# A change to a kernel

A Trainium2 kernel in raw Bass. Each change is traced through the code before it is run; then its result is given, and at the end why.

## The inputs

From the reference program:

~~~python
kernel_name = 'mk_xattn_ffn_d1_seqx_r8_256f14'
~~~

The reference program's inputs, by name, type and shape:

~~~text
x: float32 [8, 128, 256]
ctx_2048: float32 [8, 128, 256]
mask_BxS2_bk0: bool [8, 128]
L0_ffn_wa: float32 [256, 16]
L0_ffn_rg: float32 [16, 256, 128]
L0_ffn_rgb: float32 [16, 128]
L0_ffn_rw1: float32 [16, 256, 128]
L0_ffn_rb1: float32 [16, 128]
L0_ffn_rw2: float32 [16, 128, 256]
L0_ffn_rb2: float32 [16, 256]
L0_ffn_sg: float32 [2, 256, 128]
L0_ffn_sgb: float32 [2, 128]
L0_ffn_sw1: float32 [2, 256, 128]
L0_ffn_sb1: float32 [2, 128]
L0_ffn_sw2: float32 [2, 128, 256]
L0_ffn_sb2: float32 [2, 256]
~~~

## The kernel

This version passes the check below. Parts that the changes do not touch are left out, as marked.

~~~python
from contextlib import ExitStack
import concourse.bass as bass
from concourse import mybir
P = 128
F32 = mybir.dt.float32
U8 = mybir.dt.uint8
I32 = mybir.dt.int32
U32 = mybir.dt.uint32
BF16 = mybir.dt.bfloat16
ALU = mybir.AluOpType
ACT = mybir.ActivationFunctionType
AX = mybir.AxisListType
PE = mybir.EngineType.PE
DVE = mybir.EngineType.DVE
EPS = 1e-5
NEG = -1e30
def xattn_moe(nc, x, ctx_mem, mask, wa, rg, rgb, rw1, rb1, rw2, rb2, sg, sgb, sw1, sb1, sw2, sb2, out):
    T, S, D = x.shape
    E, _, F = rg.shape
    SH = sg.shape[0]
    EA = E + SH
    KC = D // P
    HALF = T * P // 2
    SCALE = float(D) ** -0.5
    GROUPS = ((0, 2), (2, 5), (5, T))
    ROUTED_TOGETHER = ((0, 4), (4, 6), (6, T))
    K = 2
    RANKS_READ = 10
    CONSTS = 6
    ROUTED_LOADS = 5 * E // 4 + 2
    XM_BANK = (0, 1, 7, 6)
    PROBS_BANK = (0, 1, 7)
    PROBS_COPIED_BY = ((0, 2, 4, 5, 6, 7), (1, 3))
    GATE_BANK = ((5, 1), (0, 2))
    UP_BANK = ((6, 3), (5, 1))
    DOWN_BANK = (2, 3, 4, 7)
    TURNED_BANK = (4, 7)
    HN_BANK = (0, 1, 7)
    NT = K * T + E - 1
    TILE_NOS = -(-NT // 4) * 4
    RING = 4
    LAST_LAG = 3
    PEELED = 7
    SLOT_RING = 6
    UNROLL = 12
    TURNS = (NT - PEELED) // UNROLL
    assert NT == PEELED + UNROLL * TURNS and UNROLL % RING == 0 and UNROLL % SLOT_RING == 0
    assert S == P and F == P and D == 2 * P and SH == 2 and E % 2 == 0
    stack = ExitStack()
    with stack:
        def sb(name, shape, dt=F32):
            return stack.enter_context(nc.sbuf_tensor(name, shape, dt))
        def sem(name):
            return stack.enter_context(nc.semaphore(name))
        bank = [stack.enter_context(nc.psum_tensor(f"bank{i}", [P, 512], F32)) for i in range(8)]
        ident = sb("ident", [P, P])
        power = sb("power", [P, T])
        ones_row = sb("ones_row", [1, P], BF16)
        zeros = sb("zeros", [P, P])
        expert_no = sb("expert_no", [P, T, E])
        xs = sb("xs", [P, T, D])
        mem = sb("mem", [P, T, D])
        mask_row = sb("mask_row", [1, T * P], U8)
        wa_sb = sb("wa_sb", [P, KC, E])
        bias_rows = sb("bias_rows", [2 * EA, F])
        b2_rows = sb("b2_rows", [EA, D])
        shut_row = sb("shut_row", [1, T * P], BF16)
        stats = sb("stats", [P, T, 6])
        mean_var = sb("mean_var", [P, T, 2])
        var_eps = sb("var_eps", [P, T])
        exp_scale = sb("exp_scale", [P, T])
        neg_scale = sb("neg_scale", [P, T])
        rows = sb("rows", [P, K, T, D + 2])
        share = rows[:, :, :, D + 1:D + 2]
        hn = rows[:, 0, :, 0:D]
        rows_dest = rows[:, :, :, :].bitcast(U32)[:, :, :, D:D + 1]
        xc = rows[:, 1, :, 0:D]
        xm_t = sb("xm_t", [P, T, 4, P])
        row_max = sb("row_max", [P, T])
        neg_max = sb("neg_max", [P, T])
        probs = sb("probs", [P, T, P])
        prob_sum = sb("prob_sum", [P, T])
        prob_inv = sb("prob_inv", [P, T])
        prob_scale = sb("prob_scale", [P, T])
        probs_t = sb("probs_t", [P, T, P])
        acc = sb("acc", [P, T, D])
        stats2 = sb("stats2", [P, T, 6])
        mean_var2 = sb("mean_var2", [P, T, 2])
        var_eps2 = sb("var_eps2", [P, T])
        rstd2 = sb("rstd2", [P, T])
        shift2 = sb("shift2", [P, T])
# ... lines 92 to 106 left out
        before = sb("before", [P, P], BF16)
# ... lines 108 to 124 left out
        w_d = sb("w_d", [P, E, D])
        bias_gu = sb("bias_gu", [P, E, 2 * F])
        slots_in = sb("slots_in", [P, SLOT_RING, D + 2])
        slots_t = sb("slots_t", [P, 2, KC, P])
# ... lines 129 to 134 left out
        slots_dram = nc.dram_tensor("slots_dram", [NT * P, D + 2], F32).ap()
        results_dram = nc.dram_tensor("results_dram", [K * T * P, D], F32).ap()
# ... lines 137 to 149 left out
        w_in = [sem("w_in0"), sem("w_in1")]
        out_done = sem("out_done")
        shut_made = sem("shut_made")
        stat_made = sem("stat_made")
        aggr_made = sem("aggr_made")
        xc_made = sem("xc_made")
        scale1_made = sem("scale1_made")
        scale1_negated = sem("scale1_negated")
        sum_bounded = sem("sum_bounded")
        xm_turned = sem("xm_turned")
        xm_copied = sem("xm_copied")
        scores_made = sem("scores_made")
        max_made = sem("max_made")
        neg_made = sem("neg_made")
        probs_made = sem("probs_made")
        probs_turned = sem("probs_turned")
        probs_copied = [sem("probs_copied_by_act"), sem("probs_copied_by_dve")]
        inv_made = sem("inv_made")
        scale_made = sem("scale_made")
        read_made = sem("read_made")
        h_made = sem("h_made")
        stat2_made = sem("stat2_made")
        aggr2_made = sem("aggr2_made")
        rstd2_made = sem("rstd2_made")
        shift2_made = sem("shift2_made")
        hn_made = [sem("hn_made_even"), sem("hn_made_odd")]
        hn_turned = sem("hn_turned")
        hn_copied = sem("hn_copied")
        logits_made = sem("logits_made")
        best_made = sem("best_made")
        best_no_made = sem("best_no_made")
        route = sem("route")
        gate_exp = sem("gate_exp")
        combine_made = sem("combine_made")
        combine_turned = sem("combine_turned")
        combine_copied = sem("combine_copied")
        bias_turned = sem("bias_turned")
        bias_copied = sem("bias_copied")
        hn_added = sem("hn_added")
        empty_made = sem("empty_made")
        dest_copied = sem("dest_copied")
        pool_waited = sem("pool_waited")
        rows_made = sem("rows_made")
        share_made = sem("share_made")
        slots_cleared = sem("slots_cleared")
        routed_in = sem("routed_in")
        taken_made = sem("taken_made")
        ranks_made = sem("ranks_made")
        slot_made = sem("slot_made")
        tile_expert_made = sem("tile_expert_made")
        slots_sent = sem("slots_sent")
        slots_read = [sem(f"slots_read{j}") for j in range(SLOT_RING)]
        slots_turned = sem("slots_turned")
        slots_copied = sem("slots_copied")
        r_up_made = sem("r_up_made")
        r_biased = sem("r_biased")
        r_gelu_made = sem("r_gelu_made")
        r_y_made = sem("r_y_made")
        r_y_turned = sem("r_y_turned")
        r_y_copied = sem("r_y_copied")
        r_down_made = sem("r_down_made")
        r_out_copied = sem("r_out_copied")
        r_out_sent = [sem(f"r_out_sent{j}") for j in range(RING)]
        picked_in = [[sem(f"picked_in{t}_{k}") for k in range(K)] for t in range(0, T, 2)]
        picked_added = sem("picked_added")
        gate_made = sem("gate_made")
        up_made = sem("up_made")
        gelu_made = sem("gelu_made")
        y_made = sem("y_made")
        first_down_made = sem("first_down_made")
        shared_made = sem("shared_made")
        down_added = sem("down_added")
        block = stack.enter_context(nc.Block())
        def experts_of(engine, n, a, b):
            a, b = a // 4 * 4, -(-b // 4) * 4
            _, values = nc.values_load_multi_w_load_instructions(
                tile_expert[0:1, bass.ds(UNROLL * n + a, b - a)], engines=(engine,), min_val=0, max_val=E - 1,
                skip_runtime_bounds_check_because="tile_expert is a minimum with E - 1 of counts")
            return dict(zip(range(a, b), values))
        def logits_bank(t):
            return bank[2 + [a <= t < b for a, b in ROUTED_TOGETHER].index(True)]
        @block.sync
        def _(sp):
            for g, (a, b) in enumerate(GROUPS):
                sp.dma_start(xs[:, a:b, :], x[a:b].rearrange("t p d -> p t d")).then_inc(x_in[g], 16)
                sp.dma_start(mem[:, a:b, :], ctx_mem[a:b].rearrange("t p d -> p t d")).then_inc(mem_in[g], 16)
                if g == 0:
                    sp.dma_start(mask_row[:, :], mask.rearrange("(o t) m -> o (t m)", o=1)).then_inc(mask_in, 16)
            sp.dma_start(wa_sb[:, :, :], wa.rearrange("(c p) e -> p c e", p=P)).then_inc(small_in, 16)
            for row, src in ((0, rgb), (E, sgb), (EA, rb1), (EA + E, sb1)):
                sp.dma_start(bias_rows[row:row + src.shape[0], :], src).then_inc(small_in, 16)
            sp.dma_start(b2_rows[0:E, :], rb2).then_inc(small_in, 16)
            sp.dma_start(b2_rows[E:EA, :], sb2).then_inc(small_in, 16)
            def load_expert(j, g, w1, w2):
                sp.dma_start(wg[:, j, :, :], g.rearrange("o (c p) f -> p (o c) f", p=P)).then_inc(w_in[j], 16)
                sp.dma_start(wu[:, j, :, :], w1.rearrange("o (c p) f -> p (o c) f", p=P)).then_inc(w_in[j], 16)
                sp.dma_start(wd[:, j, :], w2.rearrange("o f d -> f (o d)")).then_inc(w_in[j], 16)
            for j in range(SH):
                load_expert(j, sg[j:j + 1], sw1[j:j + 1], sw2[j:j + 1])
            sp.wait_ge(empty_made, 3)
            sp.dma_start(slots_dram.rearrange("(i p) d -> p i d", p=P),
                         empty[:, :].rearrange("p (o d) -> p o d", o=1).broadcast_to([P, NT, D + 2])
                         ).then_inc(slots_cleared, 16)
            for e in range(0, E, 4):
                for c in range(KC):
                    sp.dma_start(w_gu[:, c, e:e + 4, 0:F],
                                 rg[e:e + 4, c * P:(c + 1) * P, :].rearrange("e p f -> p e f")).then_inc(routed_in, 16)
                    sp.dma_start(w_gu[:, c, e:e + 4, F:2 * F],
                                 rw1[e:e + 4, c * P:(c + 1) * P, :].rearrange("e p f -> p e f")).then_inc(routed_in, 16)
                sp.dma_start(w_d[:, e:e + 4, :], rw2[e:e + 4].rearrange("e f d -> f e d")).then_inc(routed_in, 16)
            for half, src in enumerate((rgb, rb1)):
                sp.dma_start(bias_gu[:, :, half * F:(half + 1) * F],
                             src.rearrange("(o e) f -> o e f", o=1).broadcast_to([P, E, F])).then_inc(routed_in, 16)
            def read_slots(n, c):
                t = UNROLL * n + c
                sp.dma_start(slots_in[:, c % SLOT_RING, :],
                             slots_dram[bass.ds(t * P, P), :]).then_inc(slots_read[c % SLOT_RING], 16)
            sp.wait_ge(slots_sent, 16 * K * T)
            for c in range(SLOT_RING):
                read_slots(0, c)
            turns, rest = divmod(NT - SLOT_RING, UNROLL)
            with sp.Fori(0, turns) as n:
                for c in range(SLOT_RING, SLOT_RING + UNROLL):
                    sp.wait_ge(r_y_made, UNROLL * n + c - SLOT_RING + 1)
                    sp.wait_ge(dest_copied, UNROLL * n + c - SLOT_RING + 1)
                    read_slots(n, c)
            for c in range(NT - rest, NT):
                sp.wait_ge(r_y_made, c - SLOT_RING + 1)
                sp.wait_ge(dest_copied, c - SLOT_RING + 1)
                read_slots(0, c)
            for j in range(RING):
                sp.wait_ge(r_out_sent[j], 16 * len(range(j, NT, RING)))
            for t in range(0, T, 2):
                for k in range(K):
                    sp.dma_start(picked[:, k, t:t + 2, :],
                                 results_dram[(k * T + t) * P:(k * T + t + 2) * P, :].rearrange("(t p) d -> p t d", p=P)
                                 ).then_inc(picked_in[t // 2][k], 16)
            for t in range(0, T, 2):
                sp.wait_ge(picked_added, K * (t + 2))
                sp.dma_start(out[t:t + 2].rearrange("t p d -> p t d"), acc[:, t:t + 2, :]).then_inc(out_done, 16)
            sp.wait_ge(out_done, 16 * T // 2)
        @block.gpsimd
        def _(pool):
            pool.memset(ident[:, :], 0.0).then_inc(ident_made, 1)
            pool.wait_ge(ident_made, 1)
            pool.affine_select(out=ident[:, :], in_=ident[:, :], compare_op=ALU.not_equal, fill=1.0, base=0,
                               pattern=[[-1, P]], channel_multiplier=1).then_inc(ident_made, 1)
            pool.memset(power[:, :], -0.5).then_inc(power_made, 1)
            pool.memset(ones_row[:, :], 1.0).then_inc(ones_made, 1)
            pool.memset(empty[:, 0:D], 0.0).then_inc(empty_made, 1)
            pool.memset(empty[:, :].bitcast(U32)[:, D:D + 1], K * T * P).then_inc(empty_made, 1)
            pool.memset(empty[:, D + 1:D + 2], 0.0).then_inc(empty_made, 1)
            pool.wait_ge(power_made, 1)
            def inverse_deviation(mv, ve, rs, mv_sem, ve_sem, rs_sem, a, b, by):
                pool.wait_ge(mv_sem, b)
                pool.tensor_scalar(ve[:, a:b], mv[:, a:b, 1], EPS, by, ALU.add, ALU.mult).then_inc(ve_sem, 1)
                pool.wait_ge(ve_sem, b // 2)
                pool.tensor_tensor(rs[:, a:b], ve[:, a:b], power[:, a:b], ALU.pow).then_inc(rs_sem, 1)
            for t in range(0, T, 2):
                inverse_deviation(mean_var, var_eps, exp_scale, aggr_made, eps_made, scale1_made, t, t + 2, float(D))
                pool.wait_ge(scale1_made, t // 2 + 1)
                pool.tensor_scalar(neg_scale[:, t:t + 2], exp_scale[:, t:t + 2], -1.0, None,
                                   ALU.mult).then_inc(scale1_negated, 1)
            pool.iota(expert_no[:, :, :], pattern=[[0, T], [1, E]], base=0, channel_multiplier=0,
                      allow_small_or_imprecise_dtypes=True).then_inc(consts, 1)
            pool.memset(combine[:, :, E:EA], 1.0).then_inc(consts, 1)
            pool.memset(ones[:, :], 1.0).then_inc(consts, 1)
            pool.wait_ge(consts, 3)
            pool.affine_select(out=before[:, :], in_=ones[:, :], compare_op=ALU.is_gt, fill=0.0, base=0,
                               pattern=[[1, P]], channel_multiplier=-1).then_inc(consts, 1)
            pool.iota(fill_mark[:, :, :], pattern=[[0, E], [P, T]], base=0, channel_multiplier=0,
                      allow_small_or_imprecise_dtypes=True).then_inc(consts, 1)
            pool.iota(tile_no[:, :, :], pattern=[[1, TILE_NOS], [0, E]], base=0, channel_multiplier=0,
                      allow_small_or_imprecise_dtypes=True).then_inc(consts, 1)
            pool.iota(rows_dest, pattern=[[P, K * T]], base=0, channel_multiplier=1).then_inc(rows_made, 1)
            for t in range(0, T, 2):
                inverse_deviation(mean_var2, var_eps2, rstd2, aggr2_made, eps2_made, rstd2_made, t, t + 2, 1.0)
            for t in range(T):
                pool.wait_ge(hn_made[t % 2], t // 2 + 1)
                pool.tensor_tensor(acc[:, t, :], acc[:, t, :], hn[:, t, :], ALU.add).then_inc(hn_added, 1)
            pool.wait_ge(slots_cleared, 16)
            pool.wait_ge(rows_made, 1 + T)
            pool.wait_ge(share_made, K)
            pool.wait_ge(slot_made, 1)
            for t in range(T):
                for k in range(K):
                    pool.indirect_dma_start(
                        out=slots_dram[:, :], out_offset=bass.IndirectOffsetOnAxis(ap=slot[:, k, t:t + 1], axis=0),
                        in_=rows[:, k, t, :], in_offset=None).then_inc(slots_sent, 16)
            def copy_dest(n, c):
                t = UNROLL * n + c
                pool.wait_ge(slots_read[c % SLOT_RING], 16 * (n * (UNROLL // SLOT_RING) + c // SLOT_RING + 1))
                if not isinstance(t, int) or t >= RING:
                    pool.wait_ge(r_out_sent[c % RING], 16 * (n * (UNROLL // RING) + c // RING))
                pool.sem_inc(pool_waited, 1)
                pool.tensor_copy(dest[:, c % RING:c % RING + 1],
                                 slots_in[:, c % SLOT_RING, :].bitcast(U32)[:, D:D + 1]).then_inc(dest_copied, 1)
            def send_results(n, c):
                t = UNROLL * n + c
                pool.wait_ge(dest_copied, t + 1)
                pool.wait_ge(r_out_copied, t + 1)
                pool.sem_inc(pool_waited, 1)
                pool.indirect_dma_start(
                    out=results_dram[:, :],
                    out_offset=bass.IndirectOffsetOnAxis(ap=dest[:, c % RING:c % RING + 1], axis=0),
                    in_=r_out[:, c % RING, :], in_offset=None, bounds_check=K * T * P - 1, oob_is_err=False
                ).then_inc(r_out_sent[c % RING], 16)
            def step(n, c):
                s = c if isinstance(n, int) else None
                if s is None or 1 <= s < NT + 1:
                    copy_dest(n, c - 1)
                if s is None or s >= LAST_LAG:
                    send_results(n, c - LAST_LAG)
            for c in range(PEELED):
                step(0, c)
            with pool.Fori(0, TURNS) as n:
                for c in range(PEELED, PEELED + UNROLL):
                    step(n, c)
            for c in range(NT, NT + LAST_LAG):
                step(0, c)
        @block.tensor
        def _(pe):
            def turn_inputs(t):
                for g, (a, _) in enumerate(GROUPS):
                    if t == a:
                        pe.wait_ge(mem_in[g], 16)
                if t >= 4:
                    pe.wait_ge(xm_copied, t - 3)
                for c in range(KC):
                    pe.transpose(bank[XM_BANK[t % 4]][:, (KC + c) * P:(KC + c + 1) * P], mem[:, t, c * P:(c + 1) * P],
                                 ident[:, :])
                pe.wait_ge(xc_made, t + 1)
                for c in range(KC):
                    mm = pe.transpose(bank[XM_BANK[t % 4]][:, c * P:(c + 1) * P], xc[:, t, c * P:(c + 1) * P],
                                      ident[:, :])
                mm.then_inc(xm_turned, 1)
            def score(t):
                pe.wait_ge(xm_copied, t + 1)
                if t >= 4:
                    pe.wait_ge(probs_made, t - 3)
                for c in range(KC):
                    pe.matmul(bank[2 + t % 4][:, 0:P], xm_t[:, t, c, :], xm_t[:, t, KC + c, :],
                              start=(c == 0), stop=False)
                pe.matmul(bank[2 + t % 4][:, 0:P], ones_row[:, :], shut_row[:, t * P:(t + 1) * P],
                          start=False, stop=True).then_inc(scores_made, 1)
            def wait_for_probs(t):
                by_dve = t in PROBS_COPIED_BY[1]
                pe.wait_ge(probs_copied[by_dve], PROBS_COPIED_BY[by_dve].index(t) + 1)
            def turn_probs(t):
                pe.wait_ge(probs_made, t + 1)
                if t >= 3:
                    wait_for_probs(t - 3)
                else:
                    pe.wait_ge(xm_copied, T - 3 + t)
                pe.transpose(bank[PROBS_BANK[t % 3]][:, 0:P], probs[:, t, :], ident[:, :]).then_inc(probs_turned, 1)
            def stay_warm(b, products):
                for i in range(products):
                    pe.matmul(bank[b][:, 0:P], zeros[:, :], zeros[:, :], start=True, stop=True)
            pe.wait_ge(zeros_made, 1)
            stay_warm(6, 8)
            pe.wait_ge(ident_made, 2)
            turn_inputs(0)
            turn_inputs(1)
            pe.wait_ge(ones_made, 1)
            pe.wait_ge(shut_made, 1)
            score(0)
            score(1)
            turn_inputs(2)
            turn_inputs(3)
            for t in range(2, T):
                if t + 2 < T:
                    turn_inputs(t + 2)
                score(t)
                if t >= T - 3:
                    turn_probs(t - (T - 3))
            def read_out(t):
                wait_for_probs(t)
                if t >= 4:
                    pe.wait_ge(h_made, t - 3)
                else:
                    pe.wait_ge(probs_made, t + 5)
                pe.matmul(bank[2 + t % 4][:, 0:D], probs_t[:, t, :], mem[:, t, :],
                          start=True, stop=True).then_inc(read_made, 1)
            for t in range(T):
                if t + 3 < T:
                    turn_probs(t + 3)
                if t == 4:
                    stay_warm(6, 3)
                read_out(t)
            pe.wait_ge(small_in, 7 * 16)
            pe.transpose(bank[6][:, 0:2 * EA], bias_rows[:, :], ident[0:2 * EA, 0:2 * EA]).then_inc(bias_turned, 1)
            stay_warm(7, 8)
            def turn_hn(t):
                pe.wait_ge(hn_made[t % 2], t // 2 + 1)
                if t >= 3:
                    pe.wait_ge(hn_copied, t - 2)
                for c in range(KC):
                    mm = pe.transpose(bank[HN_BANK[t % 3]][:, c * P:(c + 1) * P], hn[:, t, c * P:(c + 1) * P],
                                      ident[:, :])
                mm.then_inc(hn_turned, 1)
            def logits(t):
                pe.wait_ge(hn_copied, t + 1)
                for g, (a, _) in enumerate(ROUTED_TOGETHER):
                    if t == a:
                        pe.wait_ge(h_made, T - 3 + g)
                for c in range(KC):
                    mm = pe.matmul(logits_bank(t)[:, t * E:(t + 1) * E], hn_t[:, c, t * P:(t + 1) * P], wa_sb[:, c, :],
                                   start=(c == 0), stop=(c == KC - 1))
                mm.then_inc(logits_made, 1)
            def turn_combine():
                pe.wait_ge(combine_made, 1)
                for t in range(T):
                    mm = pe.transpose(bank[TURNED_BANK[t // 4]][0:EA, (t % 4) * P:(t % 4 + 1) * P], combine[:, t, :],
                                      ident[:, :])
                mm.then_inc(combine_turned, 1)
            def ranks():
                pe.wait_ge(consts, CONSTS)
                pe.wait_ge(taken_made, 1)
                pe.matmul(bank[7][:, 0:T * E], before[:, :], taken[:, :, :], start=True, stop=False,
                          skip_group_check=True)
                for t in range(T):
                    mm = pe.matmul(bank[7][:, (t + 1) * E:(T + 1) * E], ones[:, :],
                                   taken[:, t:t + 1, :].broadcast_to([P, T - t, E]),
                                   start=False, stop=(t == T - 1), skip_group_check=True)
                mm.then_inc(ranks_made, 1)
            def shared_gate(e, h, c):
                mm = pe.matmul(bank[GATE_BANK[e][h]][:, :], wg[:, e, c, :], hn_t[:, c, h * HALF:(h + 1) * HALF],
                               start=(c == 0), stop=(c == KC - 1))
                if c == KC - 1:
                    mm.then_inc(gate_made, 1)
            def shared_up(e, h):
                if e:
                    pe.wait_ge(gelu_made, h + 1)
                for c in range(KC):
                    mm = pe.matmul(bank[UP_BANK[e][h]][:, :], wu[:, e, c, :], hn_t[:, c, h * HALF:(h + 1) * HALF],
                                   start=(c == 0), stop=(c == KC - 1))
                mm.then_inc(up_made, 1)
            def down_place(t):
                return bank[DOWN_BANK[t // 2]][:, (t % 2) * D:(t % 2 + 1) * D]
            def shared_down(e):
                for t in range(T):
                    q, r = t // (T // 2), t % (T // 2)
                    if r == 0:
                        pe.wait_ge(y_made, 2 * e + q + 1)
                        if e == 0:
                            if q == 0:
                                pe.wait_ge(y_made, 2)
                                pe.wait_ge(gelu_made, 2 * SH)
                            else:
                                pe.wait_ge(combine_copied, 2)
                    mm = pe.matmul(down_place(t), y_t[:, q, r * P:(r + 1) * P], wd[:, e, :],
                                   start=(e == 0 and t % 2 == 0), stop=False, skip_group_check=True)
                    if t % 2 and e == 0:
                        mm.then_inc(first_down_made, 1)
            def shared_biases():
                for t in range(T):
                    mm = pe.matmul(down_place(t), combine_t[:, t * P:(t + 1) * P], b2_rows[:, :],
                                   start=False, stop=True, skip_group_check=True)
                    if t % 2:
                        mm.then_inc(shared_made, 1)
            def gate_part(i):
                t, c = divmod(i, KC)
                mm = pe.matmul(bank[GATE_BANK[0][0]][:, t * P:(t + 1) * P], wg[:, 0, c, :],
                               hn_t[:, c, t * P:(t + 1) * P], start=(c == 0), stop=(c == KC - 1))
                if i == KC * T // 2 - 1:
                    mm.then_inc(gate_made, 1)
            turn_hn(0)
            turn_hn(1)
            stay_warm(HN_BANK[2], 3)
            pe.wait_ge(w_in[0], 48)
            for t in range(2, T, 2):
                logits(t - 2)
                turn_hn(t)
                if t == 2:
                    pe.wait_ge(h_made, T)
                gate_part(t - 2)
                if t < T - 2:
                    logits(t - 1)
                turn_hn(t + 1)
                gate_part(t - 1)
            logits(T - 3)
            logits(T - 2)
            logits(T - 1)
            for i in range(T - 2, KC * T // 2):
                gate_part(i)
            shared_gate(0, 1, 0)
            ranks()
            shared_gate(0, 1, 1)
            pe.wait_ge(bias_copied, 1)
            shared_up(0, 0)
            shared_up(0, 1)
            pe.wait_ge(w_in[1], 48)
            for h in range(2):
                for c in range(KC):
                    shared_gate(1, h, c)
            shared_up(1, 0)
            shared_up(1, 1)
            pe.wait_ge(best_no_made, T)
            pe.wait_ge(route, RANKS_READ)
            turn_combine()
            shared_down(0)
            shared_down(1)
            shared_biases()
            stay_warm(5, 2)
            def turn_slots(n, c):
                t = UNROLL * n + c
                pe.wait_ge(slots_read[c % SLOT_RING], 16 * (n * (UNROLL // SLOT_RING) + c // SLOT_RING + 1))
                if isinstance(t, int) and t < 2:
                    pe.wait_ge(y_made, 2 * SH)
                else:
                    pe.wait_ge(slots_copied, t - 1)
                for k in range(KC):
                    mm = pe.transpose(bank[c % 2][:, k * P:(k + 1) * P], slots_in[:, c % SLOT_RING, k * P:(k + 1) * P],
                                      ident[:, :])
                mm.then_inc(slots_turned, 1)
            def routed_up(n, c, e):
                t = UNROLL * n + c
                pe.wait_ge(slots_copied, t + 1)
                if isinstance(t, int) and t < 2:
                    pe.wait_ge(down_added, T)
                else:
                    pe.wait_ge(r_biased, t - 1)
                for k in range(KC):
                    mm = pe.matmul(bank[2 + c % 2][:, 0:2 * F], slots_t[:, c % 2, k, :],
                                   w_gu[:, k, bass.ds(e, 1), :], start=(k == 0), stop=(k == KC - 1))
                mm.then_inc(r_up_made, 1)
            def routed_down(n, c, e):
                t = UNROLL * n + c
                pe.wait_ge(r_y_copied, t + 1)
                if isinstance(t, int) and t < 2:
                    pe.wait_ge(down_added, T)
                else:
                    pe.wait_ge(r_out_copied, t - 1)
                pe.matmul(bank[6 + c % 2][:, 0:D], r_yt[:, c % 2, :], w_d[:, bass.ds(e, 1), :],
                          start=True, stop=True).then_inc(r_down_made, 1)
            def turn_y(n, c):
                t = UNROLL * n + c
                pe.wait_ge(r_y_made, t + 1)
                if isinstance(t, int) and t < 2:
                    pe.wait_ge(down_added, T)
                else:
                    pe.wait_ge(r_y_copied, t - 1)
                pe.transpose(bank[4 + c % 2][:, 0:P], r_y[:, c % 2, :], ident[:, :]).then_inc(r_y_turned, 1)
            def step(n, c, expert, load=None):
                s = c if isinstance(n, int) else None
                if s is None or s < NT:
                    turn_slots(n, c)
                if load is not None:
                    expert.update(experts_of(PE, n, *load))
                if s is None or 1 <= s < NT + 1:
                    routed_up(n, c - 1, expert[c - 1])
                if s is None or s >= LAST_LAG:
                    routed_down(n, c - LAST_LAG, expert[c - LAST_LAG])
                if s is None or 2 <= s < NT + 2:
                    turn_y(n, c - 2)
            pe.wait_ge(tile_expert_made, 1)
            pe.wait_ge(routed_in, 16 * ROUTED_LOADS)
            expert = experts_of(PE, 0, 0, PEELED - 1)
            for c in range(PEELED):
                step(0, c, expert)
            with pe.Fori(0, TURNS) as n:
                expert = {}
                for c in range(PEELED, PEELED + UNROLL):
                    step(n, c, expert, (PEELED - LAST_LAG, PEELED + UNROLL - 1) if c == PEELED else None)
            expert = experts_of(PE, 0, NT - LAST_LAG, NT)
            for c in range(NT, NT + LAST_LAG):
                step(0, c, expert)
        def each_tile(step, first=0, last=T):
            for t in range(first, last):
                step(t, t % 2)
        @block.scalar
        def _(act):
            def copy_inputs(t):
                act.wait_ge(xm_turned, t + 1)
                act.copy(xm_t[:, t, :, :], bank[XM_BANK[t % 4]][:, :]).then_inc(xm_copied, 1)
            def exp_scores(t):
                act.wait_ge(neg_made, t + 1)
                act.activation(probs[:, t, :], bank[2 + t % 4][:, 0:P], ACT.Exp,
                               bias=neg_max[:, t:t + 1], scale=exp_scale[:, t:t + 1],
                               accum_out=prob_sum[:, t:t + 1]).then_inc(probs_made, 1)
            def copy_probs(t):
                act.wait_ge(probs_turned, t + 1)
                act.copy(probs_t[:, t, :], bank[PROBS_BANK[t % 3]][:, 0:P]).then_inc(probs_copied[0], 1)
# ... lines 633 to 643 left out
            def normalise(t):
                act.wait_ge(shift2_made, t // 2 + 1)
                act.activation(hn[:, t, :], acc[:, t, :], ACT.Identity, bias=shift2[:, t:t + 1],
                               scale=rstd2[:, t:t + 1]).then_inc(hn_made[0], 1)
            def copy_hn(t):
                act.wait_ge(hn_turned, t + 1)
                act.copy(hn_t[:, :, t * P:(t + 1) * P],
                         bank[HN_BANK[t % 3]][:, 0:D].rearrange("p (c s) -> p c s", c=KC)).then_inc(hn_copied, 1)
            def copy_row(t):
                act.copy(rows[:, 1, t, 0:D], hn[:, t, :]).then_inc(rows_made, 1)
            for t in range(T + 1):
                if t % 2 == 0 and t < T:
# ... lines 656 to 674 left out
            def copy_slots(n, c):
                t = UNROLL * n + c
                act.wait_ge(slots_turned, t + 1)
                if not isinstance(t, int) or t >= 2:
                    act.wait_ge(r_up_made, t - 1)
                act.copy(slots_t[:, c % 2, :, :], bank[c % 2][:, 0:D]).then_inc(slots_copied, 1)
            def routed_gelu(n, c):
                t = UNROLL * n + c
                act.wait_ge(r_biased, t + 1)
                if not isinstance(t, int) or t >= 2:
                    act.wait_ge(r_y_made, t - 1)
                act.activation(r_gated[:, c % 2, :], biased[:, c % 2, 0:F], ACT.Gelu).then_inc(r_gelu_made, 1)
            def copy_out(n, c):
                t = UNROLL * n + c
                act.wait_ge(r_down_made, t + 1)
                if not isinstance(t, int) or t >= RING:
                    act.wait_ge(r_out_sent[c % RING], 16 * (n * (UNROLL // RING) + c // RING))
                act.copy(r_out[:, c % RING, :], bank[6 + c % 2][:, 0:D]).then_inc(r_out_copied, 1)
            def step(n, c):
                s = c if isinstance(n, int) else None
                if s is None or s < NT:
                    copy_slots(n, c)
                if s is None or 1 <= s < NT + 1:
                    routed_gelu(n, c - 1)
                if s is None or s >= LAST_LAG:
                    copy_out(n, c - LAST_LAG)
            for c in range(PEELED):
# ... lines 702 to 708 left out
        def _(dve):
            def in_turns(steps, a, b):
                for i in range(a, b + len(steps) - 1):
                    for lag, step in enumerate(steps):
                        if a <= i - lag < b:
                            step(i - lag)
            def moments(src, st, st_sem):
                def step(t):
                    dve.bn_stats(st[:, t, :], src[:, t, :]).then_inc(st_sem, 1)
                return step
            def mean_and_var(st, mv, st_sem, mv_sem):
                def step(t):
                    dve.wait_ge(st_sem, t + 1)
                    dve.bn_aggr(mv[:, t, :], st[:, t, :]).then_inc(mv_sem, 1)
                return step
            def center(t):
                dve.wait_ge(aggr_made, t + 1)
                dve.tensor_scalar(xc[:, t, :], xs[:, t, :], mean_var[:, t, 0:1], None,
                                  ALU.subtract).then_inc(xc_made, 1)
            def first_norm(g):
                dve.wait_ge(x_in[g], 16)
                in_turns([moments(xs, stats, stat_made), mean_and_var(stats, mean_var, stat_made, aggr_made),
                          center], *GROUPS[g])
# ... lines 732 to 736 left out
            def maximum(t):
                dve.wait_ge(scores_made, t + 1)
                dve.tensor_reduce(row_max[:, t:t + 1], bank[2 + t % 4][:, 0:P], AX.X, ALU.max).then_inc(max_made, 1)
            def negated(t):
                dve.wait_ge(max_made, t + 1)
                dve.wait_ge(scale1_negated, t // 2 + 1)
                dve.scalar_tensor_tensor(out=neg_max[:, t:t + 1], in0=row_max[:, t:t + 1], scalar=NEG,
                                         in1=neg_scale[:, t:t + 1], op0=ALU.max, op1=ALU.mult).then_inc(neg_made, 1)
            def copy_probs(t):
                dve.wait_ge(probs_turned, t + 1)
                dve.tensor_copy(probs_t[:, t, :], bank[PROBS_BANK[t % 3]][:, 0:P]).then_inc(probs_copied[1], 1)
# ... lines 748 to 752 left out
            in_turns([maximum, negated], T - 1, T)
            def half(v, g):
                return v[:, g * T // 2:(g + 1) * T // 2]
            def bound_sums(g):
                dve.wait_ge(probs_made, (g + 1) * T // 2)
                dve.tensor_scalar(half(prob_sum, g), half(prob_sum, g), 0.5, None, ALU.max).then_inc(sum_bounded, 1)
            def invert_sums(g):
                dve.wait_ge(sum_bounded, g + 1)
                dve.reciprocal(half(prob_inv, g), half(prob_sum, g)).then_inc(inv_made, 1)
            def readout_factors(g):
                dve.wait_ge(inv_made, g + 1)
                dve.scalar_tensor_tensor(out=half(prob_scale, g), in0=half(row_max, g), scalar=NEG,
                                         in1=half(prob_inv, g), op0=ALU.is_gt, op1=ALU.mult).then_inc(scale_made, 1)
            bound_sums(0)
            invert_sums(0)
            copy_probs(3)
            readout_factors(0)
            def second_half(t):
                if t == 1:
                    bound_sums(1)
                elif t == 2:
                    invert_sums(1)
                elif t == 3:
                    readout_factors(1)
            def add_readout(t):
                dve.wait_ge(read_made, t + 1)
                dve.wait_ge(scale_made, 2 * t // T + 1)
                dve.scalar_tensor_tensor(out=acc[:, t, :], in0=bank[2 + t % 4][:, 0:D],
                                         scalar=prob_scale[:, t:t + 1], in1=xs[:, t, :],
                                         op0=ALU.mult, op1=ALU.add).then_inc(h_made, 1)
            def moments2(t):
                dve.wait_ge(h_made, t + 1)
                moments(acc, stats2, stat2_made)(t)
            def nothing(t):
                pass
            def normalise(t):
                if t % 2 == 0:
                    dve.wait_ge(rstd2_made, t // 2 + 1)
                    dve.scalar_tensor_tensor(out=shift2[:, t:t + 1], in0=mean_var2[:, t, 0:1], scalar=-1.0,
                                             in1=rstd2[:, t:t + 1], op0=ALU.mult, op1=ALU.mult).then_inc(shift2_made, 1)
                else:
                    dve.wait_ge(rstd2_made, t // 2 + 1)
                    dve.tensor_scalar(hn[:, t, :], acc[:, t, :], mean_var2[:, t, 0:1], rstd2[:, t:t + 1],
                                      ALU.subtract, ALU.mult).then_inc(hn_made[1], 1)
            in_turns([second_half, add_readout, moments2, mean_and_var(stats2, mean_var2, stat2_made, aggr2_made),
                      nothing, normalise], 0, T)
            def largest(t):
                for a, b in ROUTED_TOGETHER:
                    if t == a:
                        dve.wait_ge(logits_made, b)
                dve.max(best[:, t, :], logits_bank(t)[:, t * E:(t + 1) * E]).then_inc(best_made, 1)
            def largest_index(t):
                dve.wait_ge(best_made, t + 1)
                dve.max_index(best_no[:, t, :], best[:, t, :], logits_bank(t)[:, t * E:(t + 1) * E]).then_inc(best_no_made, 1)
            in_turns([largest, largest_index], 0, T)
            step = [0]
            def routed(ins):
                step[0] += 1
                ins.then_inc(route, 1)
                return step[0]
            dve.wait_ge(consts, CONSTS)
            dve.wait_ge(best_no_made, T)
            for k in range(K):
                both_chosen = routed(dve.tensor_tensor(chosen[:, k, :, :], expert_no[:, :, :],
                                                       best_no[:, :, k:k + 1].broadcast_to([P, T, E]), ALU.is_equal))
            dve.wait_ge(route, both_chosen)
            dve.tensor_tensor(taken[:, :, :], chosen[:, 0, :, :], chosen[:, 1, :, :], ALU.add).then_inc(taken_made, 1)
            dve.wait_ge(gate_exp, 1)
            plus_one = routed(dve.tensor_scalar(one_plus[:, :, :], exp_neg[:, :, :], 1.0, None, ALU.add))
            dve.wait_ge(route, plus_one)
            sigmoid = routed(dve.reciprocal(exp_neg[:, :, :], one_plus[:, :, :]))
            dve.wait_ge(ranks_made, 1)
            counts = bank[7][:, T * E:(T + 1) * E]
            filled = routed(dve.tensor_tensor(fills[:, :, :],
                                              counts.rearrange("p (e o) -> p e o", o=1).broadcast_to([P, E, T]),
                                              fill_mark[:, :, :], ALU.is_gt))
            dve.wait_ge(route, sigmoid)
# ... lines 830 to 836 left out
            ranked = routed(dve.scalar_tensor_tensor(out=rank_from_end[:, :, :],
                                                     in0=tiles[:, :].rearrange("p (o e) -> p o e", o=1).broadcast_to([P, T, E]),
                                                     scalar=-float(P), in1=bank[7][:, 0:T * E].rearrange("p (t e) -> p t e", t=T),
                                                     op0=ALU.mult, op1=ALU.add))
# ... lines 841 to 846 left out
            placed = routed(dve.scalar_tensor_tensor(out=slot_of[:, :, :],
                                                     in0=end[:, :].rearrange("p (o e) -> p o e", o=1).broadcast_to([P, T, E]),
                                                     scalar=float(P), in1=rank_from_end[:, :, :],
                                                     op0=ALU.mult, op1=ALU.add))
            dve.wait_ge(route, placed)
            parted = routed(dve.tensor_tensor(slot_part[:, :, :, :].rearrange("p k t e -> p k (t e)"),
                                              chosen[:, :, :, :].rearrange("p k t e -> p k (t e)"),
                                              slot_of[:, :, :].rearrange("p (o t) e -> p o (t e)", o=1).broadcast_to([P, K, T * E]),
                                              ALU.mult))
            dve.wait_ge(route, parted)
            with nc.allow_low_precision(reason="whole numbers below 2 ** 24"):
                dve.tensor_reduce(slot[:, :, :], slot_part[:, :, :, :], AX.X, ALU.add).then_inc(slot_made, 1)
            passed = routed(dve.tensor_tensor(past[:, :, :],
                                              end[0:1, :].rearrange("p (o e) -> p o e", o=1).broadcast_to([1, TILE_NOS, E]),
                                              tile_no[:, :, :], ALU.is_le))
            dve.wait_ge(share_made, K)
            for k in range(K):
                parts_made = routed(dve.tensor_tensor(part[:, k, :, :], chosen[:, k, :, :],
                                                      share[:, k, :, :].broadcast_to([P, T, E]), ALU.mult))
            dve.wait_ge(route, passed)
            found = routed(dve.tensor_reduce(tile_expert_f[:, :], past[:, :, :], AX.X, ALU.add))
# ... lines 868 to 870 left out
            dve.wait_ge(route, found)
            dve.tensor_scalar(tile_expert[:, :], tile_expert_f[:, :], float(E - 1), None,
                              ALU.min).then_inc(tile_expert_made, 1)
            for e in range(SH):
# ... lines 875 to 887 left out
            def add_bias(n, c, e):
                t = UNROLL * n + c
                dve.wait_ge(r_up_made, t + 1)
                if not isinstance(t, int) or t >= 2:
                    dve.wait_ge(r_y_made, t - 1)
                dve.tensor_tensor(biased[:, c % 2, :], bank[2 + c % 2][:, 0:2 * F],
                                  bias_gu[:, bass.ds(e, 1), :].rearrange("p o f -> p (o f)"), ALU.add).then_inc(r_biased, 1)
            def multiply(n, c):
                t = UNROLL * n + c
                dve.wait_ge(r_biased, t + 1)
                dve.wait_ge(r_gelu_made, t + 1)
                if not isinstance(t, int) or t >= 2:
                    dve.wait_ge(r_y_turned, t - 1)
                dve.scalar_tensor_tensor(out=r_y[:, c % 2, :], in0=r_gated[:, c % 2, :],
                                         scalar=slots_in[:, c % SLOT_RING, D + 1:D + 2], in1=biased[:, c % 2, F:2 * F],
                                         op0=ALU.mult, op1=ALU.mult).then_inc(r_y_made, 1)
            def copy_y(n, c):
                t = UNROLL * n + c
                dve.wait_ge(r_y_turned, t + 1)
                if not isinstance(t, int) or t >= 2:
                    dve.wait_ge(r_down_made, t - 1)
                dve.tensor_copy(r_yt[:, c % 2, :], bank[4 + c % 2][:, 0:P]).then_inc(r_y_copied, 1)
            def step(n, c, expert):
                s = c if isinstance(n, int) else None
                if s is None or 1 <= s < NT + 1:
                    add_bias(n, c - 1, expert[c - 1])
                if s is None or 2 <= s < NT + 2:
                    copy_y(n, c - 2)
                if s is None or 1 <= s < NT + 1:
                    multiply(n, c - 1)
            dve.wait_ge(tile_expert_made, 1)
            dve.wait_ge(routed_in, 16 * ROUTED_LOADS)
            expert = experts_of(DVE, 0, 0, PEELED - 1)
            for c in range(PEELED):
# ... lines 922 to 938 left out
_INS = ["x", "ctx_2048", "mask_BxS2_bk0", "L0_ffn_wa", "L0_ffn_rg", "L0_ffn_rgb", "L0_ffn_rw1", "L0_ffn_rb1",
        "L0_ffn_rw2", "L0_ffn_rb2", "L0_ffn_sg", "L0_ffn_sgb", "L0_ffn_sw1", "L0_ffn_sb1", "L0_ffn_sw2",
        "L0_ffn_sb2"]
_OUTS = [((8, 128, 256), "float32")]
def kernel(**inputs):
# ... lines 944 to 949 left out
    for name in _INS:
        a = _np.ascontiguousarray(inputs[name])
        arrays[f"in_{name}_dram"] = a
        args.append(nc.dram_tensor(f"in_{name}_dram", a.shape, _mybir.dt.from_np(a.dtype), kind="ExternalInput").ap())
    for i, (shape, dtype) in enumerate(_OUTS):
        dt = _mybir.dt.from_np(_np.dtype(dtype))
        args.append(nc.dram_tensor(f"out_{i}_dram", shape, dt, kind="ExternalOutput").ap())
# ... lines 957 to 961 left out
~~~

## The check

Each version is built for the chip and then run in the instruction-level simulator with its race detector on. The run must end, and the outputs must be finite and agree with the reference within bounds. A version can fail by a data race, a semaphore race, a deadlock, NaN or inf, wrong values, a read of memory that it has not written, or a refusal by the build. The simulator fills memory that was never written with NaN and refuses most reads of bytes that still belong to an earlier tile.

## Change 1, to the kernel above

~~~diff
--- before.py
+++ after.py
@@ -27,7 +27,7 @@
     K = 2
     RANKS_READ = 10
     CONSTS = 6
-    ROUTED_LOADS = 5 * E // 4 + 2
+    ROUTED_LOADS = 5 * E // 4 + 4
     XM_BANK = (0, 1, 7, 6)
     PROBS_BANK = (0, 1, 7)
     PROBS_COPIED_BY = ((0, 2, 4, 5, 6, 7), (1, 3))
@@ -257,9 +257,12 @@
                     sp.dma_start(w_gu[:, c, e:e + 4, F:2 * F],
                                  rw1[e:e + 4, c * P:(c + 1) * P, :].rearrange("e p f -> p e f")).then_inc(routed_in, 16)
                 sp.dma_start(w_d[:, e:e + 4, :], rw2[e:e + 4].rearrange("e f d -> f e d")).then_inc(routed_in, 16)
-            for half, src in enumerate((rgb, rb1)):
-                sp.dma_start(bias_gu[:, :, half * F:(half + 1) * F],
-                             src.rearrange("(o e) f -> o e f", o=1).broadcast_to([P, E, F])).then_inc(routed_in, 16)
+            for e in range(0, E, E // 2):
+                for half, src in enumerate((rgb, rb1)):
+                    sp.wait_ge(slots_sent, 16 * (2 * (e // (E // 2)) + half + 1))
+                    sp.dma_start(bias_gu[:, e:e + E // 2, half * F:(half + 1) * F],
+                                 src[e:e + E // 2].rearrange("(o e) f -> o e f", o=1).broadcast_to([P, E // 2, F])
+                                 ).then_inc(routed_in, 16)
             def read_slots(n, c):
                 t = UNROLL * n + c
                 sp.dma_start(slots_in[:, c % SLOT_RING, :],
@@ -433,12 +436,10 @@
             for t in range(T):
                 if t + 3 < T:
                     turn_probs(t + 3)
-                if t == 4:
-                    stay_warm(6, 3)
                 read_out(t)
             pe.wait_ge(small_in, 7 * 16)
             pe.transpose(bank[6][:, 0:2 * EA], bias_rows[:, :], ident[0:2 * EA, 0:2 * EA]).then_inc(bias_turned, 1)
-            stay_warm(7, 8)
+            stay_warm(7, 4)
             def turn_hn(t):
                 pe.wait_ge(hn_made[t % 2], t // 2 + 1)
                 if t >= 3:
@@ -550,7 +551,7 @@
             shared_down(0)
             shared_down(1)
             shared_biases()
-            stay_warm(5, 2)
+            stay_warm(5, 5)
             def turn_slots(n, c):
                 t = UNROLL * n + c
                 pe.wait_ge(slots_read[c % SLOT_RING], 16 * (n * (UNROLL // SLOT_RING) + c // SLOT_RING + 1))
~~~

### Trace

1. The hunks, in order.
   - `ROUTED_LOADS` goes from `5 * E // 4 + 2` to `5 * E // 4 + 4`. It is used in the `routed_in` waits of PE and DVE.
   - In the SP block, two bias loads into `bias_gu` become four, each over `E // 2` experts. Before each stands a new `sp.wait_ge(slots_sent, ...)`.
   - In the PE block, `stay_warm(6, 3)` at `t == 4` is removed (bank 6), and `stay_warm(7, 8)` becomes `stay_warm(7, 4)` (bank 7).
   - In the PE block, `stay_warm(5, 2)` after `shared_biases()` becomes `stay_warm(5, 5)` (bank 5).

2. Does the `routed_in` count agree with the constant? The loop `for e in range(0, E, 4)` issues, per four experts, `2 * KC + 1 = 5` loads, since D = 2P gives KC = 2. With E a multiple of four this is `5 * E // 4`. The bias loop `range(0, E, E // 2)` has two trips, e = 0 and e = E/2, each with two halves: four loads. The total is `5 * E // 4 + 4`. For E = 16 that is 24 loads, 384 increments. PE and DVE wait for `16 * ROUTED_LOADS`, the full total, so every load has landed at that wait. The count is right.

3. Are the four loads whole and legal? The destination is `bias_gu[:, e:e + E // 2, half * F:(half + 1) * F]`, shape [128, E/2, F]. The source `src[e:e + E // 2]` is rearranged to [1, E/2, F] and broadcast to [128, E/2, F]. Shapes agree, partitions are in dim 0, and the last dim is contiguous. The two e ranges and two halves tile the whole of `bias_gu` without overlap. `add_bias` is the printed reader, after DVE's `dve.wait_ge(routed_in, 16 * ROUTED_LOADS)`. The data side closes.

4. Can the new waits block for ever? SP now stops for `slots_sent` before `routed_in` is complete. The increments come from Pool's indirect DMAs, which follow `slots_cleared` (an SP DMA issued earlier), `rows_made`, `share_made` and `slot_made`. DVE's `slot_made` needs `ranks_made`, whose PE chain needs `w_in[0]`, `small_in` and the activations, all issued by SP before the new waits. The printed DVE code reaches `slot_made` before its `routed_in` wait, and PE reaches `ranks()` before its own. The makers of `share_made` and the ACT side of `rows_made` are partly left out; nothing printed ties them to `routed_in`. The largest new value is 64, below the 256 that 16 DMAs give. No cycle appears.

5. Which increments can satisfy the new waits? The values are `16 * (2 * (e // (E // 2)) + half + 1)`: 16 at (e=0, half=0), 32 at (0, 1), 48 at (E/2, 0), 64 at (E/2, 1). The producer is this loop:
   `for t in range(T): for k in range(K): pool.indirect_dma_start(...).then_inc(slots_sent, 16)`.
   With T = 8 and K = 2, Pool issues 16 DMAs one after another. No wait stands between them, and all increment the one semaphore `slots_sent`.

6. Does 16 mean that the first DMA is complete? The Trainium skill's page on DMA bandwidth and descriptors states that a SWDGE transfer's 16 engines each post a +1 as they finish independently, and that with two transfers in flight on one semaphore a wait can pass on early completions of the later one. It prescribes one semaphore per in-flight transfer. So at value 16 the increments may be all 16 of (t=0, k=0), or 12 of that one and 4 of (t=0, k=1), or other mixtures. The value 32 may be the first two or pieces of three; 48 and 64 are the same. Different increments can meet each of these four waits.

7. Does something order those DMAs after all? Within Pool's loop there is neither a wait on `slots_sent` nor on anything else. Being on the same queue does not help: the same page says that completion is not ordered across the 16 engines. The old wait `sp.wait_ge(slots_sent, 16 * K * T)` was for 256, the sum of every increment, which only the complete set can reach. The other waits on DMA semaphores in the printed code keep to that form or to separate semaphores: `small_in` at `7 * 16`, `w_in[j]` at 48, `x_in[g]` at 16 with one DMA each, `slots_read` per ring slot, `r_out_sent` per ring slot, `picked_in` per pair and k. The new waits are the ones that stop part-way through a group in flight.

8. Is the ambiguity harmless because no data depends on it? The bias loads read inputs `rgb` and `rb1` and write `bias_gu`, which the scatters do not touch, so values cannot go wrong through these waits; they only pace the loads. The check, however, rejects a semaphore race as such: a wait that different increments can meet. Harmless data does not remove that condition, and it is present on every schedule, since the 16 DMAs are always issued without intervening waits.

9. Removed `stay_warm(6, 3)`: it carried no wait and no increment, and its product in bank 6 was never read. Bank 6 was last read for inputs by `copy_inputs(7)`, which `score(7)` already waits for through `xm_copied`. The next use is the transpose of `bias_rows`, which writes its own region. No wait leaves with the block. Closed.

10. `stay_warm(7, 4)`: bank 7 was last read as `PROBS_BANK` for t = 2 and 5, and `read_out(5)` waits for that copy through `wait_for_probs`. Fewer products only shorten the stretch. Before `turn_hn(2)`, bank 7 is again written by PE alone. Nothing opens.

11. `stay_warm(5, 5)`: three further writes follow two into bank 5. The last earlier contents are `shared_up(1, 1)`'s product, taken into `y_t`; `shared_down(1)` at q = 1 waits for `y_made` at 4, and the consumer lines are partly left out. The two earlier products already write exactly that region at the same place, and the next user is `turn_y` on PE with tile 1, after a `down_added` wait. The three extra writes are on the same queue behind them, so they add no new pair of engines.

12. Weighing: the load count, coverage, dependency cycle and warm-up edits close. The fault is the four partial waits on `slots_sent`, with 16 DMAs in flight on that semaphore. It is met at the first of them, the wait for 16 before the e = 0, half = 0 bias load. The version is expected to fail there as a semaphore race, with finite and correct values otherwise. The remaining doubt is whether the detector treats transfers of one Pool queue as ordered.

Verdict before the run: it fails with a semaphore race (chance of passing: 13 in 100).

### Result

The version failed with a semaphore race.

~~~text
SemaphoreRace: SP (I-95) waits for semaphore $168 slots_sent >= 16, which can be met by Pool (I-367) (incremented it to 16) and also by Pool (I-412) (incremented it to 256): on hardware the wait may pass after either.
~~~

## Trying a fix

Steps 5 to 8 found it: SP's I-95 is the first partial wait, `slots_sent >= 16`; Pool's I-367 brings 16 and I-412 brings 256, two of 16 unordered scatters. Each awaited scatter needs its own semaphore; waiting for all 256 would discard the staged pacing.

~~~diff
--- before.py
+++ after.py
@@ -199,4 +199,5 @@
         tile_expert_made = sem("tile_expert_made")
         slots_sent = sem("slots_sent")
+        first_sent = [sem(f"first_sent{i}") for i in range(4)]
         slots_read = [sem(f"slots_read{j}") for j in range(SLOT_RING)]
         slots_turned = sem("slots_turned")
@@ -260,5 +261,5 @@
             for e in range(0, E, E // 2):
                 for half, src in enumerate((rgb, rb1)):
-                    sp.wait_ge(slots_sent, 16 * (2 * (e // (E // 2)) + half + 1))
+                    sp.wait_ge(first_sent[2 * (e // (E // 2)) + half], 16)
                     sp.dma_start(bias_gu[:, e:e + E // 2, half * F:(half + 1) * F],
                                  src[e:e + E // 2].rearrange("(o e) f -> o e f", o=1).broadcast_to([P, E // 2, F])
@@ -268,5 +269,5 @@
                 sp.dma_start(slots_in[:, c % SLOT_RING, :],
                              slots_dram[bass.ds(t * P, P), :]).then_inc(slots_read[c % SLOT_RING], 16)
-            sp.wait_ge(slots_sent, 16 * K * T)
+            sp.wait_ge(slots_sent, 16 * (K * T - len(first_sent)))
             for c in range(SLOT_RING):
                 read_slots(0, c)
@@ -339,5 +340,6 @@
                     pool.indirect_dma_start(
                         out=slots_dram[:, :], out_offset=bass.IndirectOffsetOnAxis(ap=slot[:, k, t:t + 1], axis=0),
-                        in_=rows[:, k, t, :], in_offset=None).then_inc(slots_sent, 16)
+                        in_=rows[:, k, t, :], in_offset=None
+                    ).then_inc(first_sent[K * t + k] if K * t + k < len(first_sent) else slots_sent, 16)
             def copy_dest(n, c):
                 t = UNROLL * n + c
~~~

Each of the four bias waits now has one scatter as its only source, so 16 means that scatter is complete. The other twelve bring `slots_sent` to 192, and SP has waited for all sixteen before `read_slots`. Four more semaphores must fit in 256; with `slots_sent` at $168 and 36 declared after it, they likely do. A left-out wait for `slots_sent` at 256 would block, which is unlikely. Chance of passing: 90 in 100.

The patched version passed the check.

The run confirms that the four one-scatter semaphores and the total of 192 pass, with no second fault (the patched version was not run on a chip). The patch cures the ambiguity and keeps all four staged loads. Its cost is four semaphores; the forecast's guess that no left-out line waits for 256 met no contradiction. "Each awaited scatter needs its own semaphore" is too strict: a group awaited in full would also do. No warm-up hunk was tested alone.

## Why change 1 failed

The deciding rule is the message's own: a wait must not be one that different, unordered increments can meet. The Trainium skill's page on DMA bandwidth and descriptors agrees, as engines finish independently. The earlier `sp.wait_ge(slots_sent, 16 * K * T)` was safe because it asked for every increment.

The chip would not be harmed: the early waits only pace loads into `bias_gu`, which the scatters do not touch, and the slot reads still came after the wait for all scatters.

The trace in hindsight. Steps 5 to 8 decided it. Step 11 is false where it says "The last earlier contents are `shared_up(1, 1)`'s product": `UP_BANK` is `((6, 3), (5, 1))`, so bank 5 holds the product of `shared_up(1, 0)`, and `shared_up(1, 1)` writes bank 1. That leaves the verdict untouched. Step 12's doubt, whether the detector treats one Pool queue's transfers as ordered, is settled for the increments of these scatters on one semaphore: it does not. Steps 4 and 11 leaned partly on left-out lines; the patched version, which keeps the SP waits at the same place and passed, supports step 4's finding of no cycle.

To carry over. When a change adds a wait on a semaphore that several DMAs in flight share, check that it counts every increment on that semaphore that is ordered neither after the wait nor after the increments it counts; to wait part-way, give each group its own semaphore or order the later DMAs so, even if the wait only paces other loads.
